# A change to a kernel

A Trainium2 kernel in raw Bass. Each change is traced through the code before it is run; then its result is given, and at the end why.

## The inputs

The reference program's inputs, by name, type and shape:

~~~text
dense_ctx: float32 [512, 16]
ids: int32 [512, 40]
tbl_0: float32 [1000, 64]
tbl_1: float32 [12500, 64]
tbl_2: float32 [12500, 64]
tbl_3: float32 [1000, 64]
tbl_4: float32 [12500, 64]
tbl_5: float32 [12500, 64]
tbl_6: float32 [125000, 64]
tbl_7: float32 [12500, 64]
tbl_8: float32 [12500, 64]
tbl_9: float32 [12500, 64]
tbl_10: float32 [1000, 64]
tbl_11: float32 [12500, 64]
tbl_12: float32 [1250, 64]
tbl_13: float32 [1000, 64]
tbl_14: float32 [1250, 64]
tbl_15: float32 [1250, 64]
tbl_16: float32 [12500, 64]
tbl_17: float32 [12500, 64]
tbl_18: float32 [125000, 64]
tbl_19: float32 [1000, 64]
tbl_20: float32 [12500, 64]
tbl_21: float32 [1250, 64]
tbl_22: float32 [1000, 64]
tbl_23: float32 [1000, 64]
tbl_24: float32 [1250, 64]
tbl_25: float32 [12500, 64]
tbl_26: float32 [12500, 64]
tbl_27: float32 [12500, 64]
tbl_28: float32 [1000, 64]
tbl_29: float32 [1000, 64]
tbl_30: float32 [1250, 64]
tbl_31: float32 [1000, 64]
tbl_32: float32 [1250, 64]
tbl_33: float32 [1000, 64]
tbl_34: float32 [1000, 64]
tbl_35: float32 [1000, 64]
tbl_36: float32 [12500, 64]
tbl_37: float32 [1250, 64]
tbl_38: float32 [12500, 64]
tbl_39: float32 [1000, 64]
W_top1: float32 [796, 512]
b_top1: float32 [512]
W_top2: float32 [512, 256]
b_top2: float32 [256]
W_top3: float32 [256, 1]
L0_rec_W: float32 [780, 64, 64]
~~~

## The kernel

This version passes the check below.

~~~python
from contextlib import ExitStack
import numpy as np
import concourse.bass as bass
from concourse import mybir
F32 = mybir.dt.float32
I32 = mybir.dt.int32
ALU = mybir.AluOpType
ACT = mybir.ActivationFunctionType
P = 128
B = 512
BT = B // P
F = 40
D = 64
NB = F // 2
DENSE = 16
H1, H2 = 512, 256
M1, M2 = H1 // P, H2 // P
NQ = NB // 2
SMALL = 1000
TC = -(-SMALL // P)
SMALL_BLOCKS = [0, 2, 4]
NSM = len(SMALL_BLOCKS)
GATHERED = [k for k in range(NB) if k not in SMALL_BLOCKS]
LO, HI = 0, 1
def slots_in_order():
    slots = []
    for k in range(NB):
        slots += [("unit", k, q, h) for q in range(k // 2) for h in (LO, HI)]
        if k % 2:
            slots += [("cell", k, k // 2, 0), ("diag", k, k // 2, 0)]
    return slots
SLOTS = slots_in_order()
NS = len(SLOTS)
AT = {s: n for n, s in enumerate(SLOTS)}
FIRST_SLOT = [0] + [next(n for n, s in enumerate(SLOTS) if s[1] == k) for k in range(1, NB)]
QUAD_END = [AT["diag", 2 * m + 1, m, 0] for m in range(NQ)]
W_AT = {n: at for at, n in enumerate(n for n, s in enumerate(SLOTS) if s[0] != "diag")}
PIECE = 8
NP = -(-len(W_AT) // PIECE)
PIECE_LAST = [max(n for n, at in W_AT.items() if at // PIECE == q) for q in range(NP)]
RW = 7
FOLD_FROM = 5
def folds(m):
    if m < FOLD_FROM:
        return 0
    return m - 3 if m < NQ - 1 else m - 1
def batches_in_order():
    out = []
    for m in range(NQ):
        units = [(k, q) for k in (2 * m, 2 * m + 1) for q in range(m)]
        for j in range(m):
            r = m - 1 - j
            out.append(("units", m, units[2 * j:2 * j + 2], (r + 1) * folds(m) // m > r * folds(m) // m))
        out.append(("quad", m, [], False))
    return out
BATCHES = batches_in_order()
NBATCH = len(BATCHES)
FOLDS = [u for what, m, us, folded in BATCHES if folded for u in us]
PR, UR = 14, 3
GR, XR = 4, 4
OHR = 7
def outputs(b):
    what, m, units, folded = BATCHES[b]
    out = []
    for k, q in units:
        for a in range(2):
            halves = [(AT["unit", k, q, h], a) for h in ((LO,) if folded else (LO, HI))]
            out.append((halves, [(2 * k + a, 4 * q + f) for f in range(4)]))
    if what == "quad":
        for a in range(2):
            out.append(([(AT["cell", 2 * m + 1, m, 0], a)], [(4 * m + a, 4 * m + 2 + f) for f in range(2)]))
        out.append(([(AT["diag", 2 * m + 1, m, 0], 0)], [(4 * m + 2, 4 * m + 3), (4 * m, 4 * m + 1)]))
    return out
def places():
    out, bank, used = [], 0, [0] * 4
    for b in range(NBATCH):
        widths = [len(pairs) for _, pairs in outputs(b)]
        if any(u + w > 32 for u, w in zip(used, widths)):
            bank, used = bank + 1, [0] * 4
        out.append((bank, used[:len(widths)]))
        for g, w in enumerate(widths):
            used[g] += w
    return out
PLACES = places()
NZ = PLACES[-1][0] + 1
BANK_END = [max(b for b in range(NBATCH) if PLACES[b][0] == t) for t in range(NZ)]
OPENS = {(t, g): min(b for b in range(NBATCH) if PLACES[b][0] == t and len(PLACES[b][1]) > g)
         for t in range(NZ) for g in range(4)}
CLOSES = {(t, g): max(b for b in range(NBATCH) if PLACES[b][0] == t and len(PLACES[b][1]) > g)
          for t in range(NZ) for g in range(4)}
def batch_last(b):
    what, m, units, _ = BATCHES[b]
    return AT[("unit",) + tuple(units[-1]) + (HI,)] if units else QUAD_END[m]
SLOT_BATCH = {}
for _b in range(NBATCH):
    what, m, units, _ = BATCHES[_b]
    for _u in units:
        SLOT_BATCH[AT[("unit",) + _u + (LO,)]] = SLOT_BATCH[AT[("unit",) + _u + (HI,)]] = _b
    if what == "quad":
        SLOT_BATCH[QUAD_END[m] - 1] = SLOT_BATCH[QUAD_END[m]] = _b
def sum_slot(b):
    what, m, units, _ = BATCHES[b]
    last = batch_last(b + 1) if what == "units" and BATCHES[b + 1][0] == "quad" else batch_last(b)
    return min(last + (8 if m >= FOLD_FROM else 3), NS - 1)
DENSE_ROW = (NZ - 1) * P + P - DENSE
PRODS = [0]
for _s in SLOTS:
    PRODS.append(PRODS[-1] + (2 if _s[0] == "diag" else 1))
def item_slot(k):
    if k < 2:
        return 0
    return max(FIRST_SLOT[k] - 2, FIRST_SLOT[k - 1])
def look_up_slot(k):
    return max(item_slot(k) - 1, 0)
W1_AT = 12
def program(nc, ids, ids_small, small, row_of, w_cell, w_diag, tables, w1, w2, w3, b1, b2, dense, ident, sel, sel4, out):
    with ExitStack() as ctx:
        def sb(name, shape, dt=F32):
            return ctx.enter_context(nc.sbuf_tensor(name, shape, dt))
        def psum(name, shape):
            return ctx.enter_context(nc.psum_tensor(name, shape, F32))
        def sem(name):
            return ctx.enter_context(nc.semaphore(name))
        ids_sb = sb("ids_sb", [P, BT, F], I32)
        gath = sb("gath", [P, GR, BT, 2, D])
        xt = sb("xt", [P, XR, B])
        xq = sb("xq", [P, NQ, 2, B])
        row_sb = sb("row_sb", [P, TC])
        w_ring = sb("w_ring", [P, RW, PIECE * P])
        wd_sb = sb("wd_sb", [P, NB // 2, D])
        prod = sb("prod", [P, PR, 2, B])
        ident_sb = sb("ident_sb", [P, P])
        sel_sb = sb("sel_sb", [P, 62])
        sel4_sb = sb("sel4_sb", [P, 60])
        w3_sb = sb("w3_sb", [P, M2])
        b1_sb = sb("b1_sb", [P, M1])
        b2_sb = sb("b2_sb", [P, M2])
        late = sb("late", [P, 2 * NZ * B + M1 * H2])
        one_hot = xq[:, NQ - OHR:NQ, :, :]
        z_sb = late[:, 0:NZ * B].rearrange("p (t n) -> p t n", n=B)
        w1_sb = late[:, NZ * B:2 * NZ * B].rearrange("p (t n) -> p t n", n=H1)
        w2_sb = late[:, 2 * NZ * B:].rearrange("p (t n) -> p t n", n=H2)
        small_sb = late[:, 0:2 * NSM * TC * D].rearrange("p (f c d) -> p f c d", c=TC, d=D)
        ids_bc = late[:, 2 * NSM * TC * D:2 * NSM * (TC * D + B)].bitcast(I32).rearrange("p (f n) -> p f n", n=B)
        h1_sb = prod[:, 0:2, :, :].rearrange("p a c n -> p (a c) n")
        h2_sb = prod[:, 2, :, :]
        y_sb = prod[0:1, 3, 0, :]
        u = psum("u", [P, UR, 2, B])
        xp = psum("xp", [P, B])
        zp = psum("zp", [P, B])
        h1_ps = u[:, 0:2, :, :].rearrange("p a c n -> p (a c) n")
        h2_ps, y_ps = u[:, 2, :, :], xp[0:1, :]
        ids_in = sem("ids_in")
        row_in = sem("row_in")
        small_in = [sem(f"small_in{s}") for s in range(NSM)]
        small_first_in = sem("small_first_in")
        ids_bc_in = [sem(f"ids_bc_in{s}") for s in range(NSM)]
        ident_in = sem("ident_in")
        sel_in = sem("sel_in")
        diag_in = sem("diag_in")
        w_in = [sem(f"w_in{r}") for r in range(RW)]
        tower_in = sem("tower_in")
        gathered = [sem(f"gathered{r}") for r in range(GR)]
        hot_ready = sem("hot_ready")
        hot_used = sem("hot_used")
        item_done = sem("item_done")
        x_ready = sem("x_ready")
        xq_ready = sem("xq_ready")
        u_filled = sem("u_filled")
        prod_ready = sem("prod_ready")
        folded = sem("folded")
        summed = sem("summed")
        z_ready = sem("z_ready")
        h1_mm = sem("h1_mm")
        h1_act = sem("h1_act")
        h1_dve = sem("h1_dve")
        h2_mm = sem("h2_mm")
        h2_act = sem("h2_act")
        h2_dve = sem("h2_dve")
        y_mm = sem("y_mm")
        y_ready = sem("y_ready")
        stored = sem("stored")
        block = ctx.enter_context(nc.Block())
        @block.sync
        def _(sp):
            def load_small(s):
                sp.dma_start(ids_bc[:, 2 * s:2 * s + 2, :],
                             ids_small[:, 2 * s:2 * s + 2, :]).then_inc(ids_bc_in[s], 16)
                sp.dma_start(small_sb[:, 2 * s:2 * s + 2, :, :],
                             small[:, 2 * s:2 * s + 2, :, :]).then_inc(small_in[s], 16)
            def load_w(q):
                if q >= RW:
                    sp.wait_ge(u_filled, PIECE_LAST[q - RW] + 1)
                sp.dma_start(w_ring[:, q % RW, :], w_cell[q]).then_inc(w_in[q % RW], 16)
            sp.dma_start(ids_sb[:, :, :], ids).then_inc(ids_in, 16)
            sp.dma_start(ids_bc[:, 0:2, :], ids_small[:, 0:2, :]).then_inc(ids_bc_in[0], 16)
            sp.dma_start(small_sb[:, 0:2, 0:TC // 2, :], small[:, 0:2, 0:TC // 2, :]).then_inc(small_first_in, 16)
            sp.dma_start(small_sb[:, 0:2, TC // 2:TC, :], small[:, 0:2, TC // 2:TC, :]).then_inc(small_in[0], 16)
            sp.dma_start(ident_sb[:, :], ident).then_inc(ident_in, 16)
            load_small(1)
            load_w(0)
            sp.dma_start(sel_sb[:, :], sel).then_inc(sel_in, 16)
            sp.dma_start(sel4_sb[:, :], sel4).then_inc(sel_in, 16)
            sp.dma_start(wd_sb[:, :, :], w_diag).then_inc(diag_in, 16)
            sp.wait_ge(gathered[0], 16 * 2 * BT)
            for s in range(2, NSM):
                load_small(s)
            for q in range(1, NP):
                load_w(q)
                if q == W1_AT:
                    sp.wait_ge(item_done, SMALL_BLOCKS[-1] + 1)
                    sp.dma_start(w1_sb, w1).then_inc(tower_in, 16)
                    sp.dma_start(w2_sb, w2).then_inc(tower_in, 16)
                    sp.dma_start(w3_sb[:, :], w3).then_inc(tower_in, 16)
                    sp.dma_start(b1_sb[:, :], b1).then_inc(tower_in, 16)
                    sp.dma_start(b2_sb[:, :], b2).then_inc(tower_in, 16)
                    sp.dma_start(z_sb[P - DENSE:P, NZ - 1, :], dense).then_inc(tower_in, 16)
            sp.wait_ge(y_ready, 1)
            sp.dma_start(out, y_sb).then_inc(stored, 16)
            sp.wait_ge(stored, 16)
        @block.gpsimd
        def _(pool):
            def gather(g, half):
                k = GATHERED[g]
                f = 2 * k + half
                if half == 0 and g:
                    pool.wait_ge(gathered[(g - 1) % GR], 16 * 2 * BT * ((g - 1) // GR + 1))
                if half == 0 and g >= GR:
                    pool.wait_ge(item_done, GATHERED[g - GR] + 1)
                if half and g:
                    pool.wait_ge(gathered[g % GR], 16 * BT * (2 * (g // GR) + 1))
                for t in range(BT):
                    pool.indirect_dma_start(
                        gath[:, g % GR, t, half, :], None, tables[f],
                        bass.IndirectOffsetOnAxis(ap=ids_sb[:, t, f:f + 1], axis=0),
                    ).then_inc(gathered[g % GR], 16)
            def fold(k, q):
                lo, hi = AT["unit", k, q, LO], AT["unit", k, q, HI]
                pool.wait_ge(prod_ready, PRODS[hi + 1])
                pool.tensor_tensor(prod[:, lo % PR, :, :], prod[:, lo % PR, :, :], prod[:, hi % PR, :, :],
                                   ALU.add).then_inc(folded, 1)
            pool.wait_ge(ids_in, 16)
            for g, k in enumerate(GATHERED):
                if k <= 2 * FOLD_FROM:
                    gather(g, 0)
                    gather(g, 1)
            for k in range(2 * FOLD_FROM, NB):
                units = [(kk, q) for kk, q in FOLDS if kk == k]
                if k + 1 < NB:
                    gather(GATHERED.index(k + 1), 0)
                for kk, q in units[:len(units) // 2]:
                    fold(kk, q)
                if k + 1 < NB:
                    gather(GATHERED.index(k + 1), 1)
                for kk, q in units[len(units) // 2:]:
                    fold(kk, q)
        @block.scalar
        def _(act):
            act.dma_start(row_sb[:, :], row_of).then_inc(row_in, 16)
            def take_sums(t):
                act.wait_ge(summed, BANK_END[t] + 1)
                act.activation(z_sb[:, t, :], zp[:, :], ACT.Copy).then_inc(z_ready, 1)
            for k in range(NB):
                for t in range(NZ - 1):
                    if k and item_slot(k - 1) <= sum_slot(BANK_END[t]) < item_slot(k):
                        take_sums(t)
                act.wait_ge(item_done, k + 1)
                if k >= XR:
                    act.wait_ge(prod_ready, PRODS[QUAD_END[(k - XR) // 2] + 1])
                act.activation(xt[:, k % XR, :], xp[:, :], ACT.Copy).then_inc(x_ready, 1)
                for h in range(2):
                    for half in range(2):
                        to, of = 64 * (k % 2) + 32 * half, 64 * half + 32 * h
                        act.activation(xq[to:to + 32, k // 2, h, :], xp[of:of + 32, :],
                                       ACT.Copy).then_inc(xq_ready, 1)
            for t in range(NZ - 1):
                if sum_slot(BANK_END[t]) >= item_slot(NB - 1):
                    take_sums(t)
            act.wait_ge(summed, NBATCH)
            act.activation(z_sb[0:P - DENSE, NZ - 1, :], zp[0:P - DENSE, :], ACT.Copy).then_inc(z_ready, 1)
            act.wait_ge(tower_in, 16 * 6)
            for m in range(0, M1, 2):
                act.wait_ge(h1_mm, m + 1)
                act.activation(h1_sb[:, m, :], h1_ps[:, m, :], ACT.Relu,
                               bias=b1_sb[:, m:m + 1]).then_inc(h1_act, 1)
            act.wait_ge(h2_mm, 1)
            act.activation(h2_sb[:, 0, :], h2_ps[:, 0, :], ACT.Relu,
                           bias=b2_sb[:, 0:1]).then_inc(h2_act, 1)
            act.wait_ge(y_mm, 1)
            act.activation(y_sb, y_ps, ACT.Copy).then_inc(y_ready, 1)
        @block.tensor
        def _(pe):
            def form_item(k):
                if k:
                    pe.wait_ge(x_ready, k)
                    pe.wait_ge(xq_ready, 4 * k)
                if k in GATHERED:
                    g = GATHERED.index(k)
                    pe.wait_ge(ident_in, 16)
                    pe.wait_ge(gathered[g % GR], 16 * 2 * BT * (g // GR + 1))
                    for t in range(BT):
                        rows = gath[:, g % GR, t, :, :].rearrange("p a d -> p (a d)")
                        mm = pe.transpose(xp[:, t * P:(t + 1) * P], rows, ident_sb[:, :])
                    mm.then_inc(item_done, 1)
                    return
                s = SMALL_BLOCKS.index(k)
                if s == 0:
                    pe.wait_ge(small_first_in, 16)
                else:
                    pe.wait_ge(small_in[s], 16)
                for c in range(TC):
                    if s == 0 and c == TC // 2:
                        pe.wait_ge(small_in[0], 16)
                    pe.wait_ge(hot_ready, TC * s + c + 1)
                    for half in range(2):
                        mm = pe.matmul(xp[half * D:half * D + D, :], small_sb[:, 2 * s + half, c, :],
                                       one_hot[:, (TC * s + c) % OHR, half, :], start=c == 0, stop=c == TC - 1)
                    if c < TC - 1:
                        mm.then_inc(hot_used, 1)
                mm.then_inc(item_done, 1)
            def fill(n):
                what, k, m, h = SLOTS[n]
                if n >= UR:
                    pe.wait_ge(prod_ready, PRODS[n - UR + 1])
                if what == "diag":
                    pe.wait_ge(diag_in, 16)
                    pe.wait_ge(x_ready, k + 1)
                    pe.matmul(u[D:P, n % UR, 0, :], wd_sb[0:D, m, :], xt[0:D, (k - 1) % XR, :], start=True, stop=True)
                    pe.matmul(u[0:D, n % UR, 1, :], wd_sb[D:P, m, :], xt[D:P, k % XR, :],
                              start=True, stop=True).then_inc(u_filled, 1)
                    return
                q, at = divmod(W_AT[n], PIECE)
                if at == 0:
                    pe.wait_ge(w_in[q % RW], 16 * (q // RW + 1))
                moving = k if what == "unit" else k - 1
                if n in FIRST_SLOT:
                    pe.wait_ge(x_ready, moving + 1)
                for a in range(2):
                    rows = slice(a * D, a * D + D)
                    mm = pe.matmul(u[:, n % UR, a, :], w_ring[rows, q % RW, at * P:(at + 1) * P],
                                   xt[rows, moving % XR, :], start=True, stop=True)
                mm.then_inc(u_filled, 1)
            def sum_batch(b):
                what, m, units, is_folded = BATCHES[b]
                bank, rows = PLACES[b]
                if bank > 0 and b == BANK_END[bank - 1] + 1:
                    pe.wait_ge(z_ready, bank)
                if b == 0:
                    pe.wait_ge(sel_in, 32)
                pe.wait_ge(prod_ready, PRODS[batch_last(b) + 1])
                if is_folded:
                    pe.wait_ge(folded, FOLDS.index(units[-1]) + 1)
                outs = outputs(b)
                rounds = len(outs[0][0])
                for r in range(rounds):
                    for g, (halves, pairs) in enumerate(outs):
                        n, a = halves[r]
                        s = rows[g]
                        column = sel4_sb[:, 28 - s:60 - s] if len(pairs) == 4 else sel_sb[:, 30 - s:62 - s]
                        mm = pe.matmul(zp[32 * g:32 * g + 32, :], column, prod[:, n % PR, a, :],
                                       start=r == 0 and b == OPENS[bank, g],
                                       stop=r == rounds - 1 and b == CLOSES[bank, g])
                mm.then_inc(summed, 1)
            for n in range(NS):
                for k in range(NB):
                    if item_slot(k) == n:
                        form_item(k)
                fill(n)
                for b in range(NBATCH):
                    if sum_slot(b) == n:
                        sum_batch(b)
            pe.wait_ge(tower_in, 16 * 6)
            for t in range(NZ):
                pe.wait_ge(z_ready, t + 1)
                for m in range(M1):
                    mm = pe.matmul(h1_ps[:, m, :], w1_sb[:, t, m * P:(m + 1) * P], z_sb[:, t, :],
                                   start=t == 0, stop=t == NZ - 1)
                    if t == NZ - 1:
                        mm.then_inc(h1_mm, 1)
            for t in range(M1):
                if t % 2 == 0:
                    pe.wait_ge(h1_act, t // 2 + 1)
                else:
                    pe.wait_ge(h1_dve, t // 2 + 1)
                for m in range(M2):
                    mm = pe.matmul(h2_ps[:, m, :], w2_sb[:, t, m * P:(m + 1) * P], h1_sb[:, t, :],
                                   start=t == 0, stop=t == M1 - 1)
                    if t == M1 - 1:
                        mm.then_inc(h2_mm, 1)
            pe.wait_ge(h2_act, 1)
            pe.matmul(y_ps, w3_sb[:, 0:1], h2_sb[:, 0, :], start=True, stop=False)
            pe.wait_ge(h2_dve, 1)
            pe.matmul(y_ps, w3_sb[:, 1:2], h2_sb[:, 1, :], start=False, stop=True).then_inc(y_mm, 1)
        @block.vector
        def _(dve):
            def look_up(s):
                for c in range(TC):
                    h = TC * s + c
                    if h >= OHR:
                        s0, c0 = divmod(h - OHR, TC)
                        if c0 == TC - 1:
                            dve.wait_ge(item_done, SMALL_BLOCKS[s0] + 1)
                        else:
                            dve.wait_ge(hot_used, (TC - 1) * s0 + c0 + 1)
                    if c == 0:
                        dve.wait_ge(ids_bc_in[s], 16)
                    dve.tensor_scalar(one_hot[:, h % OHR, :, :], ids_bc[:, 2 * s:2 * s + 2, :], row_sb[:, c:c + 1],
                                      None, ALU.is_equal).then_inc(hot_ready, 1)
            def multiply(n):
                what, k, m, h = SLOTS[n]
                dve.wait_ge(u_filled, n + 1)
                if n >= PR:
                    dve.wait_ge(summed, SLOT_BATCH[n - PR] + 1)
                if what == "diag":
                    dve.tensor_tensor(prod[D:P, n % PR, 0, :], u[D:P, n % UR, 0, :], xt[D:P, (k - 1) % XR, :],
                                      ALU.mult).then_inc(prod_ready, 1)
                    dve.tensor_tensor(prod[0:D, n % PR, 0, :], u[0:D, n % UR, 1, :], xt[0:D, k % XR, :],
                                      ALU.mult).then_inc(prod_ready, 1)
                    return
                if what == "unit":
                    if k == 2 * m + 2:
                        dve.wait_ge(xq_ready, 8 * (m + 1))
                    x = xq[:, m, h, :]
                else:
                    dve.wait_ge(x_ready, k + 1)
                    x = xt[:, k % XR, :]
                x = x.unsqueeze(1).broadcast_to([P, 2, B])
                dve.tensor_tensor(prod[:, n % PR, :, :], u[:, n % UR, :, :], x, ALU.mult).then_inc(prod_ready, 1)
            dve.wait_ge(row_in, 16)
            for n in range(NS):
                for s, k in enumerate(SMALL_BLOCKS):
                    if look_up_slot(k) == n:
                        look_up(s)
                multiply(n)
            dve.wait_ge(tower_in, 16 * 6)
            for m in range(1, M1, 2):
                dve.wait_ge(h1_mm, m + 1)
                dve.tensor_scalar(h1_sb[:, m, :], h1_ps[:, m, :], b1_sb[:, m:m + 1], 0.0,
                                  ALU.add, ALU.max).then_inc(h1_dve, 1)
            dve.wait_ge(h2_mm, 2)
            dve.tensor_scalar(h2_sb[:, 1, :], h2_ps[:, 1, :], b2_sb[:, 1:2], 0.0,
                              ALU.add, ALU.max).then_inc(h2_dve, 1)
def pair_number(order, i, j):
    a, b = sorted((order[i], order[j]))
    return a * F - a * (a + 1) // 2 + b - a - 1, order[i] > order[j]
def pair_weight(w, order, i, j):
    n, swapped = pair_number(order, i, j)
    return w[n].T if swapped else w[n]
def cell_weights(w, order):
    got = np.zeros((NP, P, PIECE, P), w.dtype)
    for n, at in W_AT.items():
        what, k, m, h = SLOTS[n]
        for a in range(2):
            to = got[at // PIECE, a * D:a * D + D, at % PIECE]
            if what == "unit":
                for f in range(4):
                    to[:, 32 * f:32 * f + 32] = pair_weight(w, order, 2 * k + a, 4 * m + f)[:, 32 * h:32 * h + 32]
            else:
                for half in range(2):
                    to[:, half * D:half * D + D] = pair_weight(w, order, 4 * m + a, 4 * m + 2 + half)
    return got.reshape(NP, P, PIECE * P)
def diag_weights(w, order):
    got = np.zeros((P, NB // 2, D), w.dtype)
    for m in range(NB // 2):
        got[:D, m] = pair_weight(w, order, 4 * m, 4 * m + 1)
        got[D:, m] = pair_weight(w, order, 4 * m + 3, 4 * m + 2)
    return got
def top_rows(w, order):
    got = np.zeros((NZ * P, w.shape[1]), w.dtype)
    for b in range(NBATCH):
        bank, rows = PLACES[b]
        for g, (_, pairs) in enumerate(outputs(b)):
            for c, pair in enumerate(pairs):
                got[bank * P + 32 * g + rows[g] + c] = w[pair_number(order, *pair)[0]]
    got[DENSE_ROW:DENSE_ROW + DENSE] = w[F * (F - 1) // 2:]
    return tiles(got)
def tiles(w):
    return np.ascontiguousarray(w.reshape(-1, P, w.shape[1]).transpose(1, 0, 2))
def kernel(**inputs):
    import concourse.bacc as bacc
    from concourse.bass_utils import run_bass_kernel_spmd
    x = {name: np.asarray(a) for name, a in inputs.items()}
    sel = np.zeros((P, 62), np.float32)
    sel[:D, 30] = 1
    sel[D:, 31] = 1
    sel4 = np.zeros((P, 60), np.float32)
    for f in range(4):
        sel4[32 * f:32 * f + 32, 28 + f] = 1
    small_fields = [2 * k + half for k in SMALL_BLOCKS for half in range(2)]
    sizes = [x[f"tbl_{f}"].shape[0] for f in range(F)]
    first = [f for f in range(F) if sizes[f] == SMALL][:2 * NSM]
    rest = iter([f for f in range(F) if f not in first])
    order = [first[small_fields.index(f)] if f in small_fields else next(rest) for f in range(F)]
    ids = x["ids"][:, order]
    small = np.zeros((2 * NSM, TC * P, D), np.float32)
    for n, f in enumerate(first):
        small[n, :SMALL] = x[f"tbl_{f}"]
    data = {
        "ids": np.ascontiguousarray(ids.reshape(BT, P, F).transpose(1, 0, 2)),
        "ids_small": np.ascontiguousarray(ids[:, small_fields].T),
        "small": np.ascontiguousarray(small.reshape(2 * NSM, TC, P, D).transpose(2, 0, 1, 3)),
        "row_of": np.arange(TC * P, dtype=np.float32).reshape(TC, P).T.copy(),
        "w_cell": cell_weights(x["L0_rec_W"], order),
        "w_diag": diag_weights(x["L0_rec_W"], order),
        "w_top1": top_rows(x["W_top1"], order),
        "w_top2": tiles(x["W_top2"]),
        "w_top3": np.ascontiguousarray(x["W_top3"].reshape(M2, P).T),
        "b_top1": np.ascontiguousarray(x["b_top1"].reshape(M1, P).T),
        "b_top2": np.ascontiguousarray(x["b_top2"].reshape(M2, P).T),
        "dense": np.ascontiguousarray(x["dense_ctx"].T),
        "ident": np.eye(P, dtype=np.float32),
        "sel": sel,
        "sel4": sel4,
    }
    for f in order:
        if f not in first:
            data[f"tbl_{f}"] = x[f"tbl_{f}"]
    nc = bacc.Bacc("TRN2", target_bir_lowering=False, num_devices=1)
    arrays, aps = {}, {}
    for name, a in data.items():
        arrays[f"in_{name}"] = a
        aps[name] = nc.dram_tensor(f"in_{name}", a.shape, mybir.dt.from_np(a.dtype), kind="ExternalInput").ap()
    out = nc.dram_tensor("y", (B, 1), F32, kind="ExternalOutput").ap()
    ids_small = aps["ids_small"].unsqueeze(0).broadcast_to([P, 2 * NSM, B])
    program(nc, aps["ids"], ids_small, aps["small"], aps["row_of"],
            [aps["w_cell"][q] for q in range(NP)], aps["w_diag"], [aps.get(f"tbl_{f}") for f in order],
            aps["w_top1"], aps["w_top2"], aps["w_top3"], aps["b_top1"], aps["b_top2"], aps["dense"],
            aps["ident"], aps["sel"], aps["sel4"], out.rearrange("b o -> o b"))
    return run_bass_kernel_spmd(nc, [arrays], core_ids=[0]).results[0]["y"]
~~~

## The check

Each version is built for the chip and then run in the instruction-level simulator with its race detector on. The run must end, and the outputs must be finite and agree with the reference within bounds. A version can fail by a data race, a semaphore race, a deadlock, NaN or inf, wrong values, a read of memory that it has not written, or a refusal by the build. The simulator fills memory that was never written with NaN and refuses most reads of bytes that still belong to an earlier tile. The race detector takes semaphore waits and drains, with what follows from them, as order. Queue order serves between TensorE's matmuls and transposes, except in the row-tile case below; on another engine it does not order a compute instruction's write after an earlier compute instruction's read, whatever the distance. It also counts as data races, when nothing orders them, two engines on one PSUM bank and 32-partition quadrant, reads included; two matmuls from different row tiles of one tiling mode into one bank and quadrant; and two Pool instructions in which different Q7 cores both read or both write the same 16 partitions, the cores being counted from each operand's start partition. A wait on an engine's compute instruction covers its earlier compute instructions. Most reads of SBUF or PSUM bytes last written under another tensor's name are refused, padding included.

## Change 1, to the kernel above

~~~diff
--- before.py
+++ after.py
@@ -18,7 +18,7 @@
 NQ = NB // 2
 SMALL = 1000
 TC = -(-SMALL // P)
-SMALL_BLOCKS = [0, 2, 4]
+SMALL_BLOCKS = [0, 1, 3]
 NSM = len(SMALL_BLOCKS)
 GATHERED = [k for k in range(NB) if k not in SMALL_BLOCKS]
 LO, HI = 0, 1
@@ -38,27 +38,24 @@
 PIECE = 8
 NP = -(-len(W_AT) // PIECE)
 PIECE_LAST = [max(n for n, at in W_AT.items() if at // PIECE == q) for q in range(NP)]
-RW = 7
-FOLD_FROM = 5
-def folds(m):
-    if m < FOLD_FROM:
-        return 0
-    return m - 3 if m < NQ - 1 else m - 1
+RW = 5
+FOLDED = {4: 0, 5: 1, 6: 3, 7: 5, 8: 7, 9: 9}
+FOLDS_AFTER = [0] * 34
 def batches_in_order():
     out = []
     for m in range(NQ):
         units = [(k, q) for k in (2 * m, 2 * m + 1) for q in range(m)]
+        n = FOLDED.get(m, 0)
         for j in range(m):
-            r = m - 1 - j
-            out.append(("units", m, units[2 * j:2 * j + 2], (r + 1) * folds(m) // m > r * folds(m) // m))
+            out.append(("units", m, units[2 * j:2 * j + 2], (j + 1) * n // m > j * n // m))
         out.append(("quad", m, [], False))
     return out
 BATCHES = batches_in_order()
 NBATCH = len(BATCHES)
 FOLDS = [u for what, m, us, folded in BATCHES if folded for u in us]
-PR, UR = 14, 3
+PR, UR = 20, 3
 GR, XR = 4, 4
-OHR = 7
+OHR = 8
 def outputs(b):
     what, m, units, folded = BATCHES[b]
     out = []
@@ -98,10 +95,20 @@
         SLOT_BATCH[AT[("unit",) + _u + (LO,)]] = SLOT_BATCH[AT[("unit",) + _u + (HI,)]] = _b
     if what == "quad":
         SLOT_BATCH[QUAD_END[m] - 1] = SLOT_BATCH[QUAD_END[m]] = _b
-def sum_slot(b):
-    what, m, units, _ = BATCHES[b]
-    last = batch_last(b + 1) if what == "units" and BATCHES[b + 1][0] == "quad" else batch_last(b)
-    return min(last + (8 if m >= FOLD_FROM else 3), NS - 1)
+def groups():
+    out = []
+    for b in range(NBATCH):
+        if b and len(out[-1]) == 1 and PLACES[b][0] == PLACES[b - 1][0]:
+            out[-1].append(b)
+        else:
+            out.append([b])
+    return out
+GROUPS = groups()
+LAG = 3
+FOLD_LAG = 8
+def sum_slot(group):
+    return min(max(batch_last(b) + (FOLD_LAG if BATCHES[b][3] else LAG) for b in group), NS)
+BANK_END_SLOT = [next(sum_slot(g) for g in GROUPS if b in g) for b in BANK_END]
 DENSE_ROW = (NZ - 1) * P + P - DENSE
 PRODS = [0]
 for _s in SLOTS:
@@ -109,10 +116,11 @@
 def item_slot(k):
     if k < 2:
         return 0
-    return max(FIRST_SLOT[k] - 2, FIRST_SLOT[k - 1])
+    return max(FIRST_SLOT[k] - (1 if k < 4 else 2), FIRST_SLOT[k - 1])
 def look_up_slot(k):
-    return max(item_slot(k) - 1, 0)
+    return 0
 W1_AT = 12
+WARM = 5
 def program(nc, ids, ids_small, small, row_of, w_cell, w_diag, tables, w1, w2, w3, b1, b2, dense, ident, sel, sel4, out):
     with ExitStack() as ctx:
         def sb(name, shape, dt=F32):
@@ -145,11 +153,13 @@
         h1_sb = prod[:, 0:2, :, :].rearrange("p a c n -> p (a c) n")
         h2_sb = prod[:, 2, :, :]
         y_sb = prod[0:1, 3, 0, :]
+        zeros = prod[:, PR - 1, :, :]
         u = psum("u", [P, UR, 2, B])
         xp = psum("xp", [P, B])
         zp = psum("zp", [P, B])
-        h1_ps = u[:, 0:2, :, :].rearrange("p a c n -> p (a c) n")
-        h2_ps, y_ps = u[:, 2, :, :], xp[0:1, :]
+        h1_ps = [u[:, (NS - 3 + m // 2) % UR, m % 2, :] for m in range(M1)]
+        h2_ps, y_ps = u[:, (NS - 1) % UR, :, :], xp[0:1, :]
+        warm_ready = sem("warm_ready")
         ids_in = sem("ids_in")
         row_in = sem("row_in")
         small_in = [sem(f"small_in{s}") for s in range(NSM)]
@@ -206,6 +216,9 @@
             for s in range(2, NSM):
                 load_small(s)
             for q in range(1, NP):
+                g, half = 1 + (q - 1) // 2, (q - 1) % 2
+                if g < len(GATHERED):
+                    sp.wait_ge(gathered[g % GR], 16 * BT * (2 * (g // GR) + 1 + half))
                 load_w(q)
                 if q == W1_AT:
                     sp.wait_ge(item_done, SMALL_BLOCKS[-1] + 1)
@@ -240,20 +253,15 @@
                 pool.tensor_tensor(prod[:, lo % PR, :, :], prod[:, lo % PR, :, :], prod[:, hi % PR, :, :],
                                    ALU.add).then_inc(folded, 1)
             pool.wait_ge(ids_in, 16)
-            for g, k in enumerate(GATHERED):
-                if k <= 2 * FOLD_FROM:
-                    gather(g, 0)
-                    gather(g, 1)
-            for k in range(2 * FOLD_FROM, NB):
-                units = [(kk, q) for kk, q in FOLDS if kk == k]
-                if k + 1 < NB:
-                    gather(GATHERED.index(k + 1), 0)
-                for kk, q in units[:len(units) // 2]:
-                    fold(kk, q)
-                if k + 1 < NB:
-                    gather(GATHERED.index(k + 1), 1)
-                for kk, q in units[len(units) // 2:]:
-                    fold(kk, q)
+            done = 0
+            for g in range(len(GATHERED)):
+                for half in range(2):
+                    gather(g, half)
+                    for k, q in FOLDS[done:done + FOLDS_AFTER[2 * g + half]]:
+                        fold(k, q)
+                    done += FOLDS_AFTER[2 * g + half]
+            for k, q in FOLDS[done:]:
+                fold(k, q)
         @block.scalar
         def _(act):
             act.dma_start(row_sb[:, :], row_of).then_inc(row_in, 16)
@@ -262,7 +270,7 @@
                 act.activation(z_sb[:, t, :], zp[:, :], ACT.Copy).then_inc(z_ready, 1)
             for k in range(NB):
                 for t in range(NZ - 1):
-                    if k and item_slot(k - 1) <= sum_slot(BANK_END[t]) < item_slot(k):
+                    if k and item_slot(k - 1) <= BANK_END_SLOT[t] < item_slot(k):
                         take_sums(t)
                 act.wait_ge(item_done, k + 1)
                 if k >= XR:
@@ -271,17 +279,17 @@
                 for h in range(2):
                     for half in range(2):
                         to, of = 64 * (k % 2) + 32 * half, 64 * half + 32 * h
-                        act.activation(xq[to:to + 32, k // 2, h, :], xp[of:of + 32, :],
+                        act.activation(xq[to:to + 32, k // 2, h, :], xt[of:of + 32, k % XR, :],
                                        ACT.Copy).then_inc(xq_ready, 1)
             for t in range(NZ - 1):
-                if sum_slot(BANK_END[t]) >= item_slot(NB - 1):
+                if BANK_END_SLOT[t] >= item_slot(NB - 1):
                     take_sums(t)
             act.wait_ge(summed, NBATCH)
             act.activation(z_sb[0:P - DENSE, NZ - 1, :], zp[0:P - DENSE, :], ACT.Copy).then_inc(z_ready, 1)
             act.wait_ge(tower_in, 16 * 6)
             for m in range(0, M1, 2):
                 act.wait_ge(h1_mm, m + 1)
-                act.activation(h1_sb[:, m, :], h1_ps[:, m, :], ACT.Relu,
+                act.activation(h1_sb[:, m, :], h1_ps[m], ACT.Relu,
                                bias=b1_sb[:, m:m + 1]).then_inc(h1_act, 1)
             act.wait_ge(h2_mm, 1)
             act.activation(h2_sb[:, 0, :], h2_ps[:, 0, :], ACT.Relu,
@@ -293,7 +301,6 @@
             def form_item(k):
                 if k:
                     pe.wait_ge(x_ready, k)
-                    pe.wait_ge(xq_ready, 4 * k)
                 if k in GATHERED:
                     g = GATHERED.index(k)
                     pe.wait_ge(ident_in, 16)
@@ -361,22 +368,36 @@
                                        start=r == 0 and b == OPENS[bank, g],
                                        stop=r == rounds - 1 and b == CLOSES[bank, g])
                 mm.then_inc(summed, 1)
+            def top_tile(t):
+                pe.wait_ge(z_ready, t + 1)
+                for m in range(M1):
+                    if t == 0:
+                        pe.wait_ge(prod_ready, PRODS[NS - 2 + m // 2])
+                    mm = pe.matmul(h1_ps[m], w1_sb[:, t, m * P:(m + 1) * P], z_sb[:, t, :],
+                                   start=t == 0, stop=t == NZ - 1)
+                    if t == NZ - 1:
+                        mm.then_inc(h1_mm, 1)
+            pe.wait_ge(warm_ready, 1)
+            for _ in range(WARM):
+                pe.matmul(u[:, 0, 0, :], zeros[:, 0, 0:P], zeros[:, 1, :], start=True, stop=True)
             for n in range(NS):
                 for k in range(NB):
                     if item_slot(k) == n:
                         form_item(k)
                 fill(n)
-                for b in range(NBATCH):
-                    if sum_slot(b) == n:
+                for group in GROUPS:
+                    if sum_slot(group) == n:
+                        for b in group:
+                            sum_batch(b)
+            pe.wait_ge(tower_in, 16 * 6)
+            for t in range(NZ - 2):
+                top_tile(t)
+            for group in GROUPS:
+                if sum_slot(group) == NS:
+                    for b in group:
                         sum_batch(b)
-            pe.wait_ge(tower_in, 16 * 6)
-            for t in range(NZ):
-                pe.wait_ge(z_ready, t + 1)
-                for m in range(M1):
-                    mm = pe.matmul(h1_ps[:, m, :], w1_sb[:, t, m * P:(m + 1) * P], z_sb[:, t, :],
-                                   start=t == 0, stop=t == NZ - 1)
-                    if t == NZ - 1:
-                        mm.then_inc(h1_mm, 1)
+            for t in range(NZ - 2, NZ):
+                top_tile(t)
             for t in range(M1):
                 if t % 2 == 0:
                     pe.wait_ge(h1_act, t // 2 + 1)
@@ -426,6 +447,7 @@
                     x = xt[:, k % XR, :]
                 x = x.unsqueeze(1).broadcast_to([P, 2, B])
                 dve.tensor_tensor(prod[:, n % PR, :, :], u[:, n % UR, :, :], x, ALU.mult).then_inc(prod_ready, 1)
+            dve.memset(zeros, 0.0).then_inc(warm_ready, 1)
             dve.wait_ge(row_in, 16)
             for n in range(NS):
                 for s, k in enumerate(SMALL_BLOCKS):
@@ -435,7 +457,7 @@
             dve.wait_ge(tower_in, 16 * 6)
             for m in range(1, M1, 2):
                 dve.wait_ge(h1_mm, m + 1)
-                dve.tensor_scalar(h1_sb[:, m, :], h1_ps[:, m, :], b1_sb[:, m:m + 1], 0.0,
+                dve.tensor_scalar(h1_sb[:, m, :], h1_ps[m], b1_sb[:, m:m + 1], 0.0,
                                   ALU.add, ALU.max).then_inc(h1_dve, 1)
             dve.wait_ge(h2_mm, 2)
             dve.tensor_scalar(h2_sb[:, 1, :], h2_ps[:, 1, :], b2_sb[:, 1:2], 0.0,
~~~

### Trace

1. The diff, in order.
- `SMALL_BLOCKS` becomes [0,1,3], which changes `GATHERED`, the look-ups and the SP waits.
- `RW` 7→5, `PR` 14→20 and `OHR` 7→8 resize `w_ring`, `prod` and `one_hot`.
- `FOLDED` and the batch formula choose new folds. `FOLDS_AFTER = [0] * 34` places them.
- `groups`, `LAG`, `FOLD_LAG`, `sum_slot` and `BANK_END_SLOT` reschedule the sums.
- `item_slot` and `look_up_slot` shift item forming and look-ups.
- `zeros` and `warm_ready` are new, feeding `WARM` matmuls into `u[:, 0, 0, :]`.
- `h1_ps` becomes a list and `h2_ps` moves.
- SP gains a `gathered` wait per weight piece.
- Pool has a new gather/fold loop.
- ACT fills `xq` from `xt` instead of `xp`, and PE drops `xq_ready >= 4 * k`.
- `top_tile` splits the tower's first layer.

2. Constants. Slots: k=2 starts at 2, k=3 at 4, k=4 at 8, k=10 at 50, k=11 at 60, k=12 at 72, k=13 at 84, and NS=200. Batches: 45 unit and 10 quad, so NBATCH=55. Group 0 of the `zp` rows needs 45*4+10*2=200 rows, hence NZ=7 as before. `GATHERED` = [2,4,5,...,19], 17 items, so 34 halves match the list length.

3. Space in bytes per partition: 640+8192+8192+40960+32+20480+2560+81920+512+248+240+32+32768 = 196776. The Trainium skill's SBUF page gives about 208 KiB usable (212992), so it fits. PSUM stays 6+1+1 banks.

4. Do the look-ups, all before `multiply(0)`, block? h=8..14 wait `hot_used` 1..7 from item 0, and h=15 waits `item_done` 1. h=16..22 wait `hot_used` 8..14 from item 1, and h=23 waits `item_done` 2. PE forms items 0 and 1 at slot 0, before `fill(0)`. `ids_bc_in[2]` needs `gathered[0] >= 128`, which gather 0 gives after `ids_in` alone. No cycle here.

5. Does `one_hot` = `xq[:, 2:10]` collide with `xq` writes? ACT writes quads 0 and 1 for k=0..3. Quad 2 is first written for k=4, after `item_done >= 5`, past item 3's last read. `late` likewise is reused after `item_done >= 4` or after sums that come later. Closed.

6. Warm-up. `dve.memset(zeros, 0.0)` writes prod slot 19, and PE waits `warm_ready`. `multiply(19)` rewrites slot 19 after `u_filled >= 20`, which covers the warm matmuls. The first `fill` into that bank follows in TensorE order. The warm matmuls use all 128 rows, while slot 0 uses 64-row tiles with one row tile per bank. This closes.

7. ACT, first trip k=0:
`act.activation(xt[:, k % XR, :], xp[:, :], ACT.Copy).then_inc(x_ready, 1)`
then at once
`act.activation(xq[to:to + 32, k // 2, h, :], xt[of:of + 32, k % XR, :], ACT.Copy)`.
The second reads bytes that the first writes: `xt[0:32, 0, :]` for h=0, half=0. Does anything order them? ACT waits `item_done` and, for k>=4, `prod_ready`, both before the first copy. No `act.wait_ge(x_ready, ...)` and no drain stands between. Before the change both instructions read `xp`, so there was no such dependence.

8. Does ScalarE's queue order suffice? The engine is strict FIFO for issue, but that is not completion. The Trainium skill's VectorE page says that the drain does not make a same-engine read-after-write safe, and names a stale ScalarE accumulator output used as the next op's scale as a measured case. The check takes semaphore waits and drains as order and grants queue order only to TensorE. The adjacent write and read of `xt` are unordered at k=0, and again at k=1 and every later k. This is a data race.

9. Removed wait. PE overwrites `xp` after `x_ready >= k`, and the only remaining item read of `xp` is the `xt` copy, so that closes. ACT's rewrite of `xt[k % 4]` after its own reads for k-4: `item_done >= k + 1` implies PE saw `x_ready >= k`, i.e. ACT's copy for k-1, which covers earlier ACT instructions. For k=4 this reaches past the four reads for k=0. Closed.

10. SP. `load_w(q)` waits for gather g=1+(q-1)//2. q=1: `gathered[1] >= 64`. q=10: g=5, half 1, `gathered[1] >= 16*4*4=256`. Gather 5 needs `item_done >= 5`, formed at slot 6, with earlier pieces loaded. q=23: g=12, needing `item_done >= 12` (item 11, slot 58). Each half is waited for by Pool before the next starts, so the values are not shared by different halves. Closed.

11. Pool. With every `FOLDS_AFTER` entry 0, `FOLDS[done:done + 0]` is empty on all 34 halves, so the folds come only after gather 16. When does PE need the first? For m=5, n=1: `(j + 1) * 1 // 5 > j * 1 // 5` holds only for j=4, units (11,3),(11,4), last slot 60+9=69. With `FOLD_LAG` 8 the group sits at 77, whichever neighbour shares it (quad gives 71+3=74). There PE executes `pe.wait_ge(folded, FOLDS.index(units[-1]) + 1)`, i.e. folded >= 2.

12. Can Pool get through the gathers by then? Item 12 forms at slot 70, item 13 at 82, so with PE halted at 77 `item_done` is 13. Gather 13 needs `GATHERED[9] + 1 = 13` and passes. Gather 14 needs `GATHERED[10] + 1 = 14` and stays. Pool waits for item 13, PE waits for a fold: a cycle on every schedule. It lies at slot 77, far later than step 7.

13. Tower. `h1_ps` uses u[2] and u[0] (197%3=2, 198%3=0), guarded by PRODS[198] and PRODS[199]. `h2_ps` is u[1], slot 199, covered by the last `sum_batch`. `h1_sb` in prod slots 0 and 1 is written after `summed >= 55` on ACT and after `h1_mm` on DVE. Closed.

14. Weighing. Two faults stand. The unordered write and read of `xt` on ScalarE is met with the very first item and on every schedule. The PE/Pool cycle over `folded` and `item_done` is also certain but is reached only at slot 77. Should the detector take ScalarE queue order as enough for an adjacent read-after-write, the deadlock would be the result instead. The forecast is a data race on `xt`, met first.

Verdict before the run: it fails with a data race (chance of passing: 2 in 100).

### Result

The version failed with a data race.

~~~text
RaceCondition: Single-core race (core 0)
READ(xt) without proper synchronization with prior op WRITE(xt) which is Activation instruction #2, but this READ is only synchronized with Activation instructions through #0.
Prior Instruction I-701 : ACT Activation wait:S[item_done]>=1 out=[dt.float32@xt_set:[[2048, 128], [1, 512]]] in=[dt.float32@xp_set:[[512, 128], [1, 512]], 0, 1, 0] func=ActivationFunctionType.Copy  update:S[x_ready]++1
Current Instruction I-702 : ACT Activation out=[dt.float32@xq_set:[[10240, 32], [1, 512]]] in=[dt.float32@xt_set:[[2048, 32], [1, 512]], 0, 1, 0] func=ActivationFunctionType.Copy  update:S[xq_ready]++1
~~~

## Trying a fix

Step 7 found it: the copy into `xt` that raises `x_ready` (I-701) and the `xq` copy that reads it (I-702) have no wait between them. A wait on `x_ready` for `k + 1` must stand there. The cycle of steps 11 and 12 remains behind it, so `FOLDS_AFTER` must place folds between gathers.

~~~diff
--- before.py
+++ after.py
@@ -41,5 +41,4 @@
 RW = 5
 FOLDED = {4: 0, 5: 1, 6: 3, 7: 5, 8: 7, 9: 9}
-FOLDS_AFTER = [0] * 34
 def batches_in_order():
     out = []
@@ -54,4 +53,5 @@
 NBATCH = len(BATCHES)
 FOLDS = [u for what, m, us, folded in BATCHES if folded for u in us]
+FOLDS_AFTER = [(sum(kk == k - 1 for kk, q in FOLDS) + half) // 2 for k in GATHERED for half in range(2)]
 PR, UR = 20, 3
 GR, XR = 4, 4
@@ -277,4 +277,5 @@
                     act.wait_ge(prod_ready, PRODS[QUAD_END[(k - XR) // 2] + 1])
                 act.activation(xt[:, k % XR, :], xp[:, :], ACT.Copy).then_inc(x_ready, 1)
+                act.wait_ge(x_ready, k + 1)
                 for h in range(2):
                     for half in range(2):
~~~

The wait orders all four reads after their `xt` write. Folds of item 11 now follow the halves of gather 9, whose `item_done >= 9` is met at slot 30, so the sum at slot 77 gets its two folds. Later folds of k go around the gather of k+1, and those of 19 come last; each needs only products that earlier gathers allow. The group slots rise in order and SBUF use is unchanged. A hidden race in the new tower order is the main risk. Chance of passing: 87 in 100.

The patched version passed the check.

The run confirms that the two mends together pass the check; it was not run on a chip. The wait cures the race by ordering a real write before its reads, and gives up the overlap of the two ACT copies. The try's "must" is too strict, since the check would also take a drain between them as order. Spreading the folds removes the cycle by the recount, but no run tested that hunk alone or met the deadlock itself. It gives up the placement of all folds after the last gather.

## Why change 1 failed

The deciding rule is the check's: waits and drains order, and queue order serves only TensorE. In the starting kernel both ACT copies read `xp`, so the second read nothing that the first wrote.

The second fault, found by recount and met by no run, has its own rule: an in-order queue must not hold work that another engine awaits behind a wait which only that engine's later progress can meet.

For the chip, the Trainium skill's VectorE page reports that the vendor's compiler treats a same-engine read-after-write as needing a semaphore, and gives a measured stale ScalarE accumulator output used as the next `scale`. That is not a ScalarE tile read again from column 0. Back-to-back ACTIVATEs overlap by about 93 ns, so harm is possible but unsettled.

The trace in hindsight. The forecast was right. Steps 7 and 8 decided it, naming the exact pair of the message.

Step 10 has false words: "Each half is waited for by Pool before the next starts". Gather 0 is the exception, since `if half and g:` skips the wait for g=0. Its waiters ask for the full 128, so the closure stands.

The first run settles that the detector refuses ScalarE queue order for an adjacent read-after-write, the doubt left in step 14. The fold cycle of steps 11 and 12 recounts correctly (folded >= 2 at slot 77, gather 14 needing `item_done` 14), but the race stopped that run first. The patched version no longer has the cycle: its `FOLDS_AFTER` puts the two folds of item 11 after the halves of gather 9.

To carry over. When an instruction's source on an engine other than TensorE is moved to a buffer that an earlier instruction of that engine writes, look between the two for a drain or for a wait from which the writer's completion follows. A wait that stands before the writer cannot cover it.
